# A change to a kernel

A Trainium2 kernel in raw Bass. Each change is traced through the code before it is run; then its result is given, and at the end why.

## The inputs

From the reference program:

~~~python
kernel_name = 'mk_adaln_ffn_d1_seqx_r8_3a8685'
~~~

The reference program's inputs, by name, type and shape:

~~~text
x: float32 [32, 32, 512]
itok_B_0_23: int32 [32]
L0_cond_W: float32 [512, 512]
L0_cond_b: float32 [512]
L0_cond_lora_As: float32 [32, 512, 16]
L0_cond_lora_Bs: float32 [32, 16, 512]
L0_ffn_router_w: float32 [512, 16]
L0_ffn_router_b: float32 [16]
L0_ffn_router_bias: float32 [16]
L0_ffn_ew1: float32 [16, 512, 128]
L0_ffn_eb1: float32 [16, 128]
L0_ffn_ew2: float32 [16, 512, 128]
L0_ffn_eb2: float32 [16, 128]
L0_ffn_ew3: float32 [16, 128, 512]
L0_ffn_eb3: float32 [16, 512]
L0_ffn_sw1: float32 [512, 256]
L0_ffn_sb1: float32 [256]
L0_ffn_sw2: float32 [512, 256]
L0_ffn_sb2: float32 [256]
L0_ffn_sw3: float32 [256, 512]
L0_ffn_sb3: float32 [512]
~~~

## The kernel

This version passes the check below. Parts that the changes do not touch are left out, as marked.

~~~python
from contextlib import ExitStack
import concourse.bass as bass
from concourse import mybir
F32 = mybir.dt.float32
F32R = mybir.dt.float32r
I32 = mybir.dt.int32
U32 = mybir.dt.uint32
BF16 = mybir.dt.bfloat16
ALU = mybir.AluOpType
ACT = mybir.ActivationFunctionType
AX = mybir.AxisListType
P = 128
SEQS, SEQ_LEN, DIM = 32, 32, 512
T = SEQS * SEQ_LEN
TILES = T // P
KC = DIM // P
SLOTS, RANK = 32, 16
LORA_SCALE = 32 / RANK
SEQ_PER_GROUP = P // RANK
COLS, QUARTER = 32, P // 32
GROUPS_L = SEQS * RANK // P
GT = T // GROUPS_L
E, INTER, SHARED = 16, 128, 256
GROUPS, PER_GROUP, LIM, K = 4, 4, 2, 2
PAIRS = 4
TOP = 8
BLOCKS = (K * T + E * (P - 1)) // P
FULL = K * T // P
BPAD = 32
W12 = KC * 2 * INTER
IC = SHARED // P
HALF = T // 2
XCHUNKS = GROUPS_L + 1
WARM_UP = 10
LOW_ON_PE = (5, 6, 7)
STACK = 96
BIG = 3.0e38
UNROLL = 4
AHEAD = UNROLL + 2
XT_RING = 4
EXPERTS_PER_LOAD = 4
ARENA_KIB = 180
LOOP_END = BLOCKS - BLOCKS % UNROLL
DRAINED = BLOCKS - LOOP_END
Y_RING = UNROLL
LOOP_AT, LEFT_AT, LOW_AT = range(BPAD, BPAD + 3)
STORED_AT = BPAD + 4
LOW_STORED_AT = STORED_AT + TILES // 2 * Y_RING
LOW_BLOCKS = (K * T - T) // P
UPPER_W12 = E // 2 * W12
STAGES = TILES // 2 + 1
assert E // 2 == TILES == 2 * GROUPS_L
assert K <= LIM and 2 * PAIRS == TILES and P == 1 << 7
assert LOOP_END == 28 and DRAINED == UNROLL - 1 == 3 and FULL % UNROLL == 0
def program(nc, x, xT, seq_slot, condWT, cond_b, lora, router_w, router_b, router_bias,
            w12, b12, w3, b3s, sw12, sb12, sw3, out):
    xt_rows = nc.dram_tensor("xt_rows", (T, DIM), F32, kind="Internal").ap()
    y_rows = nc.dram_tensor("y_rows", (K * T + BLOCKS * P, DIM), F32, kind="Internal").ap()
    with ExitStack() as ctx:
        def sb(name, shape, dt=F32):
            return ctx.enter_context(nc.sbuf_tensor(name, shape, dt))
        def sem(name):
            return ctx.enter_context(nc.semaphore(name))
        bank = [ctx.enter_context(nc.psum_tensor(f"bank{i}", [P, 512], F32)) for i in range(8)]
        rw_raw = sb("rw_raw", [P, KC, E])
        rw_split = sb("rw_split", [P, KC, 2, E], F32R)
        b3s_raw = sb("b3s_raw", [STACK, DIM])
        b3s_split = sb("b3s_split", [STACK, DIM], F32R)
        condb_sb = sb("condb_sb", [P, DIM])
        rbias_sb = sb("rbias_sb", [P, E])
        sb12_sb = sb("sb12_sb", [P, 2, IC])
        b12_sb = sb("b12_sb", [P, E * 2])
        b12_now = sb("b12_now", [P, 2, 2])
# ... lines 74 to 84 left out
        def at(kib, name, shape, dt=F32):
            return nc.alloc_sbuf_tensor_at(name, shape, dt, offset=arena_at + kib * 1024)
        xT_split = [(at(32 + 8 * g, f"xT_h{g}", [P, 2, KC, P], F32R), at(36 + 8 * g, f"xT_l{g}", [P, 2, KC, P], F32R))
                    for g in range(GROUPS_L)]
# ... lines 89 to 91 left out
        condW_split = at(64, "condW_h", [P, KC, DIM], F32R), at(72, "condW_l", [P, KC, DIM], F32R)
# ... lines 93 to 100 left out
        x_sb = at(112, "x_sb", [P, TILES, DIM])
# ... lines 102 to 107 left out
        sw3_split = at(148, "sw3_h", [P, IC, DIM], F32R), at(144, "sw3_l", [P, IC, DIM], F32R)
# ... lines 109 to 116 left out
        hsT_split = at(152, "hsT_h", [P, IC, T], F32R), at(160, "hsT_l", [P, IC, T], F32R)
# ... lines 118 to 129 left out
        cols = sb("cols", [P, BPAD])
# ... lines 131 to 134 left out
        both = sb("both", [P, E])
# ... lines 136 to 147 left out
        val = sb("val", [P, K, TILES])
# ... lines 149 to 153 left out
        gateT = sb("gateT", [STACK, T], F32R)
# ... lines 155 to 192 left out
        sw12_in, experts_in = sem("sw12_in"), sem("experts_in")
        lora_in = [sem(f"lora_in{g}") for g in range(GROUPS_L)]
        condW_hi, condW_done, rw_hi, rw_done = sem("condW_hi"), sem("condW_done"), sem("rw_hi"), sem("rw_done")
        xT_hi, xT_done, sw12_hi, sw12_done = sem("xT_hi"), sem("xT_done"), sem("sw12_hi"), sem("sw12_done")
        loraA_copied, both_ready, xt_whole, loraB_hi, loraB_done = (
            sem("loraA_copied"), sem("both_ready"), sem("xt_whole"), sem("loraB_hi"), sem("loraB_done"))
# ... lines 199 to 206 left out
        logits_done, shifted, exp_done, dve_step = sem("logits_done"), sem("shifted"), sem("exp_done"), sem("dve_step")
# ... lines 208 to 221 left out
            sem("w12_ready"))
        b12_ready = sem("b12_ready")
        y_done, y_copied = sem("y_done"), sem("y_copied")
        y_scattered = [sem(f"y_scattered{s}") for s in range(Y_RING)]
        shared_done = sem("shared_done")
        diag_ready = sem("diag_ready")
        low_in = sem("low_in")
        high_in = [sem(f"high_in{n}") for n in range(TILES // 2)]
        acc_done, out_stored = sem("acc_done"), sem("out_stored")
        def xT_place(g):
            return xT_raw2 if g == 2 else xT_raw[:, g % 3]
        def xt_place(i):
            return xt_ring[i % XT_RING // 2][:, i % 2, :]
        def y_place(s):
            return y_ring[s % Y_RING // 2][:, s % 2, :]
        def stored(eng, at, least):
            return [eng.value_load(eid[0:1, at + s:at + s + 1], min_val=16 * least // Y_RING,
                                   max_val=16 * -(-BLOCKS // Y_RING)) for s in range(Y_RING)]
        def cond_bank(i):
            return bank[(0, 1, 7)[i % 3]]
        def hidden_bank(u, m):
            return bank[((7, 0), (2, 3), (1, 5), (7, 6))[u][m]]
        def gate_bank(s):
            return bank[2 + s % 2]
        def up_bank(s):
            return bank[(7, 4)[s % 2]]
        def shared_bank(i):
            return bank[(7, 0, 1, 2, 3, 4, 5, 6)[i]]
        def low_tiles(first, i, n=1):
            return low_sb[:, bass.ds(first + i * DIM, n * DIM)]
        def low_at(eng):
            return eng.value_load(eid[0:1, LOW_AT:LOW_AT + 1], min_val=0, max_val=UPPER_W12)
        def last_group(eng):
            return eng.value_load(eid[0:1, LOOP_AT:LOOP_AT + 1], min_val=FULL - UNROLL, max_val=LOOP_END - UNROLL)
        def blocks_left(eng):
            return eng.value_load(eid[0:1, LEFT_AT:LEFT_AT + 1], min_val=0, max_val=DRAINED)
        def each_group(eng, first, top, group):
            with eng.Fori(first, FULL, UNROLL) as b:
                group(b)
            with eng.If(top >= FULL):
                with eng.Fori(FULL, LOOP_END, UNROLL) as b:
                    with eng.If(b < top + UNROLL):
                        group(b)
        def drained(eng, left, drain):
            for n in range(1, DRAINED + 1):
                with eng.If(left == n):
                    drain(n)
        def load_experts(eng, first, last, w_sb, w):
            n, width = min(EXPERTS_PER_LOAD, last - first), w.shape[-1]
            for e in range(first, last, n):
                eng.dma_start(w_sb[:, e * width:(e + n) * width].rearrange("p (e c) -> p e c", e=n),
                              w[e:e + n].rearrange("e p c -> p e c")).then_inc(experts_in, 16)
        def xT_chunk(c):
            return (0, slice(c, c + 1)) if c < 2 else (c - 1, slice(0, 2))
        block = ctx.enter_context(nc.Block())
        @block.sync
        def _(sp):
            def load_xT(c):
                g, tiles = xT_chunk(c)
                if c == 4:
                    sp.wait_ge(xT_done, 2)
                    sp.wait_ge(lh_done, 1)
                sp.dma_start(xT_place(g)[:, tiles],
                             xT.rearrange("(g i) p k t -> g p i k t", i=2)[g][:, tiles]).then_inc(xT_in[c], 16)
            load_xT(0)
            sp.dma_start(slot_i[:], seq_slot).then_inc(seq_in, 16)
            load_xT(1)
            sp.dma_start(condW_raw[:, 3, :], condWT[3]).then_inc(condW_in[3], 16)
            load_xT(2)
            sp.dma_start(condb_sb[:], cond_b.partition_broadcast(P)).then_inc(small_in, 16)
            sp.dma_start(rw_raw[:], router_w).then_inc(small_in, 16)
            sp.dma_start(rb_col[:], router_b).then_inc(small_in, 16)
            sp.dma_start(rbias_sb[:], router_bias.partition_broadcast(P)).then_inc(small_in, 16)
            sp.dma_start(sb12_sb[:], sb12).then_inc(small_in, 16)
            sp.dma_start(b12_sb[:], b12).then_inc(small_in, 16)
            sp.dma_start(b3s_raw[:], b3s).then_inc(b3s_in, 16)
            load_xT(3)
            sp.wait_ge(condW_done, KC)
            sp.dma_start(sw12_raw[:], sw12).then_inc(sw12_in, 16)
            sp.dma_start(sw3_raw[:], sw3).then_inc(sw3_in, 16)
            load_xT(4)
            for i in range(TILES):
                sp.wait_ge(xt_ready, i + 1)
                sp.dma_start(xt_rows[i * P:(i + 1) * P, :], xt_place(i)).then_inc(xt_stored[i % XT_RING], 16)
                if i % 2 == 1:
                    sp.wait_ge(cond_done, i + 1)
                    load_experts(sp, E // 2 + i - 1, E // 2 + i + 1, w12_sb, w12)
            sp.wait_ge(sw12_done, 2)
            sp.wait_ge(xT_done, XCHUNKS)
            load_experts(sp, 0, E, w3_sb, w3)
            sp.wait_ge(sh_up_done, 2 * IC)
            sp.wait_ge(low_known, 1)
            first = low_at(sp)
            low_counts = stored(sp, LOW_STORED_AT, LOW_BLOCKS)
            counts = [stored(sp, STORED_AT + n * Y_RING, LOW_BLOCKS) for n in range(TILES // 2)]
            for i in range(TILES):
                sp.wait_ge(y_copied, UNROLL + i)
                sp.dma_start(x_sb[:, i, :], x[i * P:(i + 1) * P, :]).then_inc(x_in, 16)
            by_tile = y_rows[0:K * T, :].rearrange("(k i p) d -> k p i d", k=K, p=P)
            for s in range(Y_RING):
                sp.wait_ge(y_scattered[s], low_counts[s])
                sp.sem_inc(low_stored, 1)
            sp.wait_ge(low_stored, Y_RING)
            for n in range(TILES // 2):
                sp.dma_start(low_tiles(first, 2 * n, 2).rearrange("p (i d) -> p i d", i=2), by_tile[0][:, 2 * n:2 * n + 2]
                             ).then_inc(low_in, 16)
            for n in range(TILES // 2):
                for s in range(Y_RING):
                    sp.wait_ge(y_scattered[s], counts[n][s])
                    sp.sem_inc(rows_stored[n], 1)
                sp.wait_ge(rows_stored[n], Y_RING)
                sp.dma_start(low_tiles(first, TILES + 2 * n, 2).rearrange("p (i d) -> p i d", i=2),
                             by_tile[1][:, 2 * n:2 * n + 2]).then_inc(high_in[n], 16)
            for n in range(TILES):
                sp.wait_ge(acc_done, n + 1)
                sp.dma_start(out[n * P:(n + 1) * P, :], x_sb[:, n, :]).then_inc(out_stored, 16)
            sp.wait_ge(out_stored, 16 * TILES)
        @block.gpsimd
        def _(pool):
            pool.iota(part_i[:], pattern=[[0, 1]], base=0, channel_multiplier=1).then_inc(consts_ready, 1)
            pool.iota(cols_i[:], pattern=[[1, P]], base=0, channel_multiplier=0).then_inc(consts_ready, 1)
            pool.iota(slot_no_i[:], pattern=[[P, BPAD]], base=0, channel_multiplier=1).then_inc(consts_ready, 1)
            pool.memset(ident[:], 0.0).then_inc(pool_step, 1)
            pool.memset(lmask[:], LORA_SCALE).then_inc(pool_step, 1)
            pool.memset(ones[:], 1.0).then_inc(pool_step, 1)
            pool.memset(tri16[:], 1.0).then_inc(pool_step, 1)
            pool.memset(tmp[:], 0.0).then_inc(pool_step, 1)
            pool.wait_ge(pool_step, 5)
            pool.affine_select(out=ident[:], in_=ident[:], compare_op=ALU.not_equal, fill=1.0, base=0,
                               pattern=[[-1, P]], channel_multiplier=1).then_inc(consts_ready, 1)
            pool.affine_select(out=lmask[:], in_=lmask[:], compare_op=ALU.is_ge, fill=0.0, base=0,
                               pattern=[[-RANK, SEQ_PER_GROUP], [0, SEQ_LEN]],
                               channel_multiplier=1).then_inc(pool_step, 1)
            pool.wait_ge(pool_step, 6)
            pool.affine_select(out=lmask[:], in_=lmask[:], compare_op=ALU.is_ge, fill=0.0, base=RANK - 1,
# ... lines 357 to 360 left out
            def gather_lora(g):
                if g >= 2:
                    pool.wait_ge(loraA_turned, g - 1)
                    pool.wait_ge(loraB_done, g - 1)
                pool.indirect_dma_start(lora_raw[:, g % 2, :], None, lora,
                                        bass.IndirectOffsetOnAxis(ap=lora_row[:, g:g + 1], axis=0)).then_inc(lora_in[g], 16)
            pool.wait_ge(lora_row_ready, 1)
            gather_lora(0)
# ... lines 369 to 387 left out
            def gather(b):
                if b >= 4:
                    pool.wait_ge(xg_turned, b - 3)
                pool.indirect_dma_start(xg_sb[:, b % 4, :], None, xt_rows,
                                        bass.IndirectOffsetOnAxis(ap=slot_tok[:, b:b + 1], axis=0)
                                        ).then_inc(gathered[b % 4], 16)
            def scatter(b):
                pool.wait_ge(y_copied, b + 1)
                pool.indirect_dma_start(y_rows, bass.IndirectOffsetOnAxis(ap=slot_row[:, b:b + 1], axis=0),
                                        y_place(b), None).then_inc(y_scattered[b % Y_RING], 16)
            def group(g):
                for b in range(g * UNROLL, (g + 1) * UNROLL):
                    if b + AHEAD < BPAD:
                        gather(b + AHEAD)
                    scatter(b)
# ... lines 403 to 420 left out
        def _(act):
            def hi_xT(c):
                g, tiles = xT_chunk(c)
                act.wait_ge(xT_in[c], 16)
                act.copy(xT_split[g][0][:, tiles], xT_place(g)[:, tiles]).then_inc(xT_hi, 1)
            def hi_condW(k):
                act.wait_ge(condW_in[k], 16)
                act.copy(condW_split[0][:, k, :], condW_raw[:, k, :]).then_inc(condW_hi, 1)
            def hi_lora(g):
                act.wait_ge(loraA_turned, g + 1)
                if g >= 1:
                    act.wait_ge(lh_done, g)
                act.copy(loraA_sb[:], bank[5][:].rearrange("p (k r) -> p k r", k=KC)).then_inc(loraA_copied, 1)
                if g >= 2:
                    act.wait_ge(cond_done, 2 * g - 2)
                act.copy(loraB_split[0][:, g % 2], lora_raw[:, g % 2, DIM:2 * DIM]).then_inc(loraB_hi, 1)
            def hi_lhT(g):
                act.wait_ge(lh_masked, g + 1)
                if g >= 1:
                    act.wait_ge(cond_done, 2 * g)
                act.copy(lhT_split[0][:, 0:P], lhT_sb[:, 0:P]).then_inc(lhT_hi, 1)
            def hi_xtT(i):
                act.wait_ge(xt_turned, i + 1)
                n, t = i * P // HALF, i * P % HALF
                if i >= 2:
                    act.wait_ge(lgT_done, i // 2)
                    act.wait_ge(xtT_done, i - 1)
                act.copy(xtT_whole[i % 2][:], bank[2 + i % 2][:].rearrange("p (k t) -> p k t", k=KC)).then_inc(xt_whole, 1)
                act.wait_ge(xt_whole, i + 1)
                act.copy(xtT_split[n][0][:, :, t:t + P], xtT_whole[i % 2][:]).then_inc(xtT_hi, 1)
            def exps(q):
                tiles = slice(2 * q, 2 * q + 2)
                act.wait_ge(shifted, q + 1)
                act.activation(ex[:, tiles], lgs[:, tiles], ACT.Exp).then_inc(exp_done, 1)
            def copy_lgT(q):
                act.wait_ge(lgT_done, q + 1)
                act.activation(lgT[:], bank[6][:, 0:2 * P], ACT.Identity, bias=rb_col[:, 0:1]).then_inc(lgT_copied, 1)
# ... lines 458 to 460 left out
            act.wait_ge(xT_in[0], 16)
            act.copy(xT_split[0][0][:, 0, 0:KC // 2], xT_raw[:, 0, 0, 0:KC // 2]).then_inc(first_hi, 1)
            act.copy(xT_split[0][0][:, 0, KC // 2:], xT_raw[:, 0, 0, KC // 2:]).then_inc(xT_hi, 1)
            hi_condW(1)
            hi_xT(1)
# ... lines 466 to 493 left out
            def gate_silu(u):
                act.wait_ge(sh_gate_done, u + 1)
                if u >= 2:
                    act.wait_ge(sh_hidden, u - 1)
                act.activation(sg_sb[:, u % 2, :], hidden_bank(u, 0)[:], ACT.Silu,
                               bias=sb12_sb[:, 0, u % IC:u % IC + 1]).then_inc(sh_silu, 1)
            def hi_hs(u):
                act.wait_ge(sh_hidden, u + 1)
                n, c = u // IC, u % IC
                act.copy(hsT_split[0][:, c, n * HALF:(n + 1) * HALF], hsT_sb[:, c, n * HALF:(n + 1) * HALF]).then_inc(hs_hi, 1)
            gate_silu(0)
            gate_silu(1)
# ... lines 506 to 513 left out
            act.wait_ge(sw3_in, 16)
            act.copy(sw3_split[0][:], sw3_raw[:]).then_inc(sw3_hi, 1)
            act.wait_ge(b3s_in, 16)
            act.copy(b3s_split[:], b3s_raw[:]).then_inc(b3s_hi, 1)
            def copy_xgT(b, s):
                act.wait_ge(xg_turned, b + 1)
                act.copy(xgT_sb[:, s % 2], bank[s % 2][:].rearrange("p (k t) -> p k t", k=KC)).then_inc(xgT_copied, 1)
            def expert_of(b):
                return act.value_load(eid[0:1, bass.ds(b, 1)], min_val=0, max_val=E - 1)
            def take_w12(b, s, e):
                if not (isinstance(b, int) and b < 2):
                    act.wait_ge(up_half, b - 1)
                act.copy(w12_now[:, s % 2, :], w12_sb[:, bass.ds(e * W12, W12)]).then_inc(w12_ready, 1)
            def take_b12(b, s, e):
                if not (isinstance(b, int) and b < 2):
                    act.wait_ge(h_ready, b - 1)
                act.copy(b12_now[:, s % 2, :], b12_sb[:, bass.ds(2 * e, 2)]).then_inc(b12_ready, 1)
            def silu(b, s):
                act.wait_ge(b12_ready, b + 1)
                act.wait_ge(gate_half, b + 1)
                act.activation(glT_sb[:, s % 2, :], gate_bank(s)[:, 0:P], ACT.Silu, bias=b12_now[:, s % 2, 0:1]
                               ).then_inc(act_ready, 1)
            def steps(b, s):
                e = expert_of(b + 2)
                copy_xgT(b + 2, s + 2)
                take_w12(b + 2, s + 2, e)
                silu(b + 1, s + 1)
                take_b12(b + 2, s + 2, e)
            act.wait_ge(eid_ready, 1)
            act.wait_ge(experts_in, 16 * ((E + E // 2) // EXPERTS_PER_LOAD + E // 2 // 2))
            act.wait_ge(sh_up_done, IC)
            e = expert_of(0)
            take_w12(0, 0, e)
# ... lines 547 to 550 left out
            take_b12(1, 1, e)
            act.wait_ge(sh_up_done, 2 * IC)
            copy_xgT(0, 0)
            copy_xgT(1, 1)
            for n in range(2):
                act.wait_ge(gateT_done, n + 1)
                act.copy(gateT[:, n * 512:(n + 1) * 512], bank[4 + n][0:STACK, :]).then_inc(gateT_copied, 1)
            silu(0, 0)
            hi_hs(2)
            hi_hs(3)
            top = last_group(act)
            left = blocks_left(act)
            def group(b):
                for s in range(UNROLL):
                    steps(b + s, s)
            def drain(n):
                for s in range(n):
                    if s + 2 < n:
                        e = expert_of(top + (UNROLL + s + 2))
                        copy_xgT(top + (UNROLL + s + 2), s + 2)
                        take_w12(top + (UNROLL + s + 2), s + 2, e)
                    if s + 1 < n:
                        silu(top + (UNROLL + s + 1), s + 1)
                    if s + 2 < n:
                        take_b12(top + (UNROLL + s + 2), s + 2, e)
            each_group(act, 0, top, group)
            drained(act, left, drain)
            for n, i in enumerate(LOW_ON_PE):
                act.activation(diag[:, n, :], ident[:], ACT.Copy, scale=val[:, 0, i:i + 1]).then_inc(diag_ready, 1)
        @block.vector
        def _(dve):
            made = [0]
            def then(ins):
                made[0] += 1
                ins.then_inc(dve_step, 1)
                dve.wait_ge(dve_step, made[0])
            def over_tiles(ap, n=TILES):
                return ap.unsqueeze(1).to_broadcast([P, n, E])
            def over_experts(ap, n=TILES):
                return ap.unsqueeze(2).to_broadcast([P, n, E])
            dve.memset(lhT_sb[:, 0:P], 0.0).then_inc(zeros_ready, 1)
            dve.wait_ge(consts_ready, 3)
            then(dve.tensor_scalar(part16_i[:], part_i[:], RANK - 1, None, ALU.bitwise_and))
            then(dve.tensor_copy(part16[:], part16_i[:]))
            dve.wait_ge(seq_in, 16)
            then(dve.tensor_copy(slot_f[:], slot_i[:]))
            then(dve.tensor_scalar(slot_f2[:], slot_f[:], float(RANK), None, ALU.mult))
            dve.tensor_scalar(lora_row[:], slot_f2[:], part16[:, 0:1], None, ALU.add).then_inc(lora_row_ready, 1)
            def rest(lo, whole, hi, made_sem):
                dve.tensor_tensor(lo, whole, hi.bitcast(F32), ALU.subtract).then_inc(made_sem, 1)
            def lo_condW(k):
                dve.wait_ge(condW_hi, k + 1)
                rest(condW_split[1][:, k, :], condW_raw[:, k, :], condW_split[0][:, k, :], condW_done)
            def lo_xT(c):
                g, tiles = xT_chunk(c)
                hi, lo = xT_split[g]
                dve.wait_ge(xT_hi, c + 1)
                rest(lo[:, tiles], xT_place(g)[:, tiles], hi[:, tiles], xT_done)
            def lo_lora(g):
                dve.wait_ge(loraB_hi, g + 1)
                rest(loraB_split[1][:, g % 2], lora_raw[:, g % 2, DIM:2 * DIM], loraB_split[0][:, g % 2], loraB_done)
            def mask_lh(g):
                dve.wait_ge(lh_done, g + 1)
                halves = "p (h t) -> p h t"
                dve.tensor_tensor(lhT_sb[:, 0:P].rearrange(halves, h=2),
                                  bank[4][:, 0:P // 2].unsqueeze(1).to_broadcast([P, 2, P // 2]),
                                  lmask[:, 0:QUARTER].rearrange("p q r -> p (q r)").rearrange(halves, h=2), ALU.mult
                                  ).then_inc(lh_masked, 1)
                dve.wait_ge(lhT_hi, g + 1)
                rest(lhT_split[1][:, 0:P], lhT_sb[:, 0:P], lhT_split[0][:, 0:P], lhT_done)
            def add_cond(i):
                dve.wait_ge(cond_done, i + 1)
                if i >= XT_RING:
                    dve.wait_ge(xt_stored[i % XT_RING], 16 * (i // XT_RING))
                dve.tensor_tensor(xt_place(i), cond_bank(i)[:], condb_sb[:], ALU.add).then_inc(xt_ready, 1)
            def lo_xtT(i):
                dve.wait_ge(xtT_hi, i + 1)
                n, t = i * P // HALF, i * P % HALF
                rest(xtT_split[n][1][:, :, t:t + P], xtT_whole[i % 2][:], xtT_split[n][0][:, :, t:t + P], xtT_done)
            lg = bank[6][:, 2 * P:3 * P].rearrange("p (i e) -> p i e", e=E)
            def shift_logits(q):
                tiles = slice(2 * q, 2 * q + 2)
                dve.wait_ge(logits_done, q + 1)
                then(dve.tensor_reduce(red[:, tiles], lg[:, tiles], AX.X, ALU.max))
                dve.tensor_tensor(lgs[:, tiles], lg[:, tiles], over_experts(red[:, tiles], 2), ALU.subtract).then_inc(shifted, 1)
# ... lines 636 to 658 left out
            rest(xT_split[0][1][:, 0, 0:KC // 2], xT_raw[:, 0, 0, 0:KC // 2], xT_split[0][0][:, 0, 0:KC // 2], first_done)
            dve.wait_ge(xT_hi, 1)
            rest(xT_split[0][1][:, 0, KC // 2:], xT_raw[:, 0, 0, KC // 2:], xT_split[0][0][:, 0, KC // 2:], xT_done)
            lo_condW(1)
# ... lines 663 to 705 left out
            def hidden(u):
                dve.wait_ge(sh_up_done, u + 1)
                dve.wait_ge(sh_silu, u + 1)
                n, c = u // IC, u % IC
                dve.scalar_tensor_tensor(out=hsT_sb[:, c, n * HALF:(n + 1) * HALF], in0=hidden_bank(u, 1)[:],
                                         scalar=sb12_sb[:, 1, c:c + 1], in1=sg_sb[:, u % 2, :],
                                         op0=ALU.add, op1=ALU.mult).then_inc(sh_hidden, 1)
            dve.wait_ge(consts_ready, 8)
            choose(PAIRS - 2)
# ... lines 715 to 731 left out
            NJ = K * TILES
# ... lines 733 to 773 left out
            LAST, LOW = TILES // 2 - 1, TILES // 2
# ... lines 775 to 790 left out
            def times_up(b, s):
                dve.wait_ge(up_half, b + 1)
                dve.wait_ge(act_ready, b + 1)
                dve.scalar_tensor_tensor(out=hT_sb[:, s % 2, :], in0=up_bank(s)[:, 0:P], scalar=b12_now[:, s % 2, 1:2],
                                         in1=glT_sb[:, s % 2, :], op0=ALU.add, op1=ALU.mult).then_inc(h_ready, 1)
            def copy_y(b, s):
                dve.wait_ge(y_done, b + 1)
                if not (isinstance(b, int) and b < Y_RING):
                    dve.wait_ge(y_scattered[s % Y_RING], (b - s % Y_RING) * (16 // Y_RING))
                dve.tensor_copy(y_place(s), bank[5 + s % 2][:]).then_inc(y_copied, 1)
            times_up(0, 0)
            def rest_hs(u):
                dve.wait_ge(hs_hi, u + 1)
                n, c = u // IC, u % IC
                unit = (slice(None), c, slice(n * HALF, (n + 1) * HALF))
                rest(hsT_split[1][unit], hsT_sb[unit], hsT_split[0][unit], hs_done)
            def rest_sw3(c):
                dve.wait_ge(sw3_hi, 1)
                rest(sw3_split[1][:, c, :], sw3_raw[:, c, :], sw3_split[0][:, c, :], sw3_done)
            def rest_b3s():
                dve.wait_ge(b3s_hi, 1)
                dve.tensor_tensor(b3s_split[32:64, :], b3s_raw[32:64, :], b3s_split[32:64, :].bitcast(F32), ALU.subtract
                                  ).then_inc(b3s_done, 1)
            for b in range(2 * UNROLL):
# ... lines 815 to 827 left out
                if b == 6:
                    first = low_at(dve)
            def group(b):
                for s in range(UNROLL):
                    times_up(b + (s + 1), s + 1)
                    copy_y(b + s, s)
            def drain(n):
                for s in range(n):
                    if s + 1 < n:
                        times_up(top + (UNROLL + s + 1), s + 1)
                    copy_y(top + (UNROLL + s), s)
            each_group(dve, 2 * UNROLL, top, group)
            drained(dve, left, drain)
            dve.wait_ge(x_in, 16 * TILES)
            added = {}
            def add(i, ins):
                made[0] += 1
                added[i] = made[0]
                ins.then_inc(dve_step, 1)
            def add_low(i):
                add(i, dve.scalar_tensor_tensor(out=x_sb[:, i, :], in0=low_tiles(first, i), scalar=val[:, 0, i:i + 1],
                                                in1=x_sb[:, i, :], op0=ALU.mult, op1=ALU.add))
            def add_high(i):
                dve.wait_ge(high_in[i // 2], 16)
                if i in added:
                    dve.wait_ge(dve_step, added[i])
                add(i, dve.scalar_tensor_tensor(out=x_sb[:, i, :], in0=low_tiles(first, TILES + i), scalar=val[:, 1, i:i + 1],
                                                in1=x_sb[:, i, :], op0=ALU.mult, op1=ALU.add))
            def add_shared(i):
                dve.wait_ge(shared_done, i + 1)
                dve.wait_ge(dve_step, added[i])
                dve.tensor_tensor(x_sb[:, i, :], x_sb[:, i, :], shared_bank(i)[:], ALU.add).then_inc(acc_done, 1)
            dve.wait_ge(low_in, 16 * TILES // 2)
            add_low(0)
            add_low(1)
            add_high(0)
            add_high(1)
            add_shared(0)
            add_low(2)
            add_shared(1)
            add_high(2)
            add_low(3)
            add_shared(2)
            add_high(3)
            add_low(4)
            add_shared(3)
            add_high(4)
            add_high(5)
            add_shared(4)
            add_high(6)
            add_shared(5)
            add_high(7)
            add_shared(6)
            add_shared(7)
        @block.tensor
        def _(pe):
            def product(out, a, b, start, stop):
                for n, (p, q) in enumerate(((0, 0), (0, 1), (1, 0))):
                    mm = pe.matmul(out, a[p], b[q], start=(start and n == 0), stop=(stop and n == 2))
                return mm
            def xT_tile(k, i):
                return [part[:, i % 2, k, :] for part in xT_split[i // 2]]
            def cond_w_first():
                w_hi, w_lo = (part[:, 0, :] for part in condW_split)
                x_hi, x_lo = xT_tile(0, 0)
                pe.wait_ge(condW_hi, 1)
                pe.wait_ge(first_hi, 1)
                pe.matmul(cond_bank(0)[:], x_hi, w_hi, start=True, stop=False)
                pe.wait_ge(condW_done, 1)
                pe.matmul(cond_bank(0)[:], x_hi, w_lo, start=False, stop=False)
                pe.wait_ge(first_done, 1)
                pe.matmul(cond_bank(0)[:], x_lo, w_hi, start=False, stop=False)
            def cond_w(i, first, last):
                if i == 0 and first == KC // 2:
                    pe.wait_ge(xT_done, 1)
                if first == 0:
                    pe.wait_ge(xT_done, i + 1 if i < 2 else i // 2 + 2)
                    if i >= 3:
                        pe.wait_ge(xt_ready, i - 2)
                for k in range(first, last):
                    if i == 0:
                        pe.wait_ge(condW_done, k + 1)
                    product(cond_bank(i)[:], xT_tile(k, i), [part[:, k, :] for part in condW_split],
                            start=(k == 0), stop=False)
            def turn_lora(g):
                pe.wait_ge(lora_in[g], 16)
                for k in range(KC):
                    mm = pe.transpose(bank[5][:, k * P:(k + 1) * P], lora_raw[:, g % 2, k * P:(k + 1) * P], ident[:])
                mm.then_inc(loraA_turned, 1)
            def lora_h(g):
                pe.wait_ge(loraA_copied, g + 1)
                if g == 0:
                    pe.wait_ge(xT_in[0], 16)
                pe.wait_ge(xT_in[g + 1], 16)
                for k in range(KC):
                    for c in range(QUARTER):
                        cols, t = slice(c * COLS, (c + 1) * COLS), c % 2 * P // 2
                        mm = pe.matmul(bank[4][cols, 0:P // 2], loraA_sb[:, k, cols],
                                       xT_place(g)[:, c // 2, k, t:t + P // 2], start=(k == 0), stop=(k == KC - 1))
                mm.then_inc(lh_done, 1)
            def cond_lora(g):
                pe.wait_ge(lhT_done, g + 1)
                pe.wait_ge(loraB_done, g + 1)
                for n, (p, q) in enumerate(((0, 0), (0, 1), (1, 0))):
                    for i in range(2 * g, 2 * g + 2):
                        rows = slice(i % 2 * P // 2, (i % 2 + 1) * P // 2)
                        mm = pe.matmul(cond_bank(i)[:], lhT_split[p][rows, 0:P], loraB_split[q][rows, g % 2, :],
                                       start=False, stop=(n == 2))
                        if n == 2:
                            mm.then_inc(cond_done, 1)
            def turn_xt(i):
                pe.wait_ge(xt_ready, i + 1)
                if i >= 2:
                    pe.wait_ge(xt_whole, i - 1)
                for k in range(KC):
                    mm = pe.transpose(bank[2 + i % 2][:, k * P:(k + 1) * P], xt_place(i)[:, k * P:(k + 1) * P], ident[:])
                mm.then_inc(xt_turned, 1)
            def logits_turned(q):
                pe.wait_ge(xt_whole, 2 * q + 2)
                if q >= 1:
                    pe.wait_ge(shifted, q)
                for i in range(2):
                    for k in range(KC):
                        mm = pe.matmul(bank[6][k * COLS:(k + 1) * COLS, i * P:(i + 1) * P],
                                       rw_split[:, k].rearrange("p m e -> p (m e)").bitcast(F32), xtT_whole[i][:, k, :],
                                       start=True, stop=True)
                mm.then_inc(lgT_done, 1)
            def logits(q):
                if q == 0:
                    pe.wait_ge(both_ready, 1)
                pe.wait_ge(lgT_copied, q + 1)
                for i in range(2 * q, 2 * q + 2):
                    mm = pe.matmul(bank[6][:, 2 * P + i * E:2 * P + (i + 1) * E], lgT[:, (i % 2) * P:(i % 2 + 1) * P],
                                   both[:], start=True, stop=True)
                mm.then_inc(logits_done, 1)
            def shared_up(u, parts=(0, 1), first=0, last=KC):
                n, c = u // IC, u % IC
                if first == 0:
                    pe.wait_ge(xtT_done, (n + 1) * TILES // 2)
                if u == 3 and first == 0 and parts[0] == 0:
                    pe.wait_ge(sh_hidden, 1)
                for m in parts:
                    if u == 3 and m == 1:
                        pe.wait_ge(slot_tok_ready, 1)
                    for k in range(first, last):
                        mm = product(hidden_bank(u, m)[:], [part[:, m, k, c * P:(c + 1) * P] for part in sw12_split],
                                     [part[:, k, :] for part in xtT_split[n]], start=(k == 0), stop=(k == KC - 1))
                    if last == KC:
                        mm.then_inc((sh_gate_done, sh_up_done)[m], 1)
            pe.wait_ge(zeros_ready, 1)
            for _ in range(WARM_UP):
                pe.matmul(bank[7][:, 0:P], lhT_sb[:, 0:P], lhT_sb[:, 0:P], start=True, stop=True)
            cond_w_first()
            cond_w(0, 1, KC // 2)
            cond_w(1, 0, KC // 2)
            cond_w(0, KC // 2, KC)
            cond_w(1, KC // 2, KC)
            pe.wait_ge(consts_ready, 4)
            turn_lora(0)
            cond_w(2, 0, KC // 2)
            lora_h(0)
            for i in range(TILES):
                g = i // 2 + 1
                if i == 0:
                    cond_w(2, KC // 2, KC)
                if i % 2 == 0:
                    cond_lora(i // 2)
                if 0 < i < TILES - 2:
                    cond_w(i + 2, KC // 2, KC)
                if i == TILES - 2:
                    pe.wait_ge(sw12_done, 2)
                if i >= TILES - 2:
                    shared_up(0, (0,), (i - TILES + 2) * KC // 2, (i - TILES + 3) * KC // 2)
                if i % 2 == 0 and i >= 2:
                    logits_turned((i - 2) // 2)
                if i % 2 == 0 and g < GROUPS_L:
                    turn_lora(g)
                if i % 2 == 1 and g < GROUPS_L:
                    lora_h(g)
                turn_xt(i)
                if i + 3 < TILES:
                    cond_w(i + 3, 0, KC // 2)
                if i == 1:
                    pe.wait_ge(rw_done, 1)
                if i % 2 == 0 and i >= 2:
                    logits((i - 2) // 2)
            shared_up(0, (1,), 0, KC // 2)
# ... lines 1015 to 1024 left out
            mm.then_inc(counts_done, 1)
            pe.matmul(bank[4][:, 0:P], upper_b[:], chosen[:].rearrange("p i e -> p (i e)"), start=True, stop=False)
            for i in range(TILES - 1):
                n = TILES - 1 - i
                mm = pe.matmul(bank[4][:, (i + 1) * E:P], ones_b[:], chosen[:, i, :].unsqueeze(1).to_broadcast([P, n, E]),
                               start=False, stop=(i == TILES - 2))
            mm.then_inc(ranks_done, 1)
            shared_up(1, (1,))
# ... lines 1033 to 1044 left out
            def turn_xg(b, s):
                pe.wait_ge(gathered[s % 4], ((b - s % 4) + 4) * 4)
                for k in range(KC):
                    mm = pe.transpose(bank[s % 2][:, k * P:(k + 1) * P], xg_sb[:, s % 4, k * P:(k + 1) * P], ident[:])
                mm.then_inc(xg_turned, 1)
            def expert_of(b):
                return pe.value_load(eid[0:1, bass.ds(b, 1)], min_val=0, max_val=E - 1)
            def up(b, s):
                pe.wait_ge(xgT_copied, b + 1)
                pe.wait_ge(w12_ready, b + 1)
                if isinstance(b, int) and b == 0:
                    pe.wait_ge(sh_silu, 4)
                if isinstance(b, int) and b == 1:
                    pe.wait_ge(gateT_copied, 1)
                for m, (half, half_done) in enumerate(((gate_bank(s), gate_half), (up_bank(s), up_half))):
                    for k in range(KC):
                        mm = pe.matmul(half[:, 0:P], w12_now[:, s % 2, (2 * k + m) * INTER:(2 * k + m + 1) * INTER],
                                       xgT_sb[:, s % 2, k, :], start=(k == 0), stop=(k == KC - 1))
                    mm.then_inc(half_done, 1)
            def down(b, s):
                e = expert_of(b)
                pe.wait_ge(h_ready, b + 1)
                if isinstance(b, int) and b < 2:
                    pe.wait_ge((gateT_copied, sh_hidden)[b], (2, 4)[b])
                else:
                    pe.wait_ge(y_copied, b - 1)
                pe.matmul(bank[5 + s % 2][:], hT_sb[:, s % 2, :], w3_sb[:, bass.ds(e * DIM, DIM)],
                          start=True, stop=True).then_inc(y_done, 1)
            def steps(b, s):
                turn_xg(b + 2, s + 2)
                up(b + 1, s + 1)
                down(b, s)
# ... lines 1077 to 1088 left out
            for b in range(UNROLL):
# ... lines 1090 to 1094 left out
                if b == 2:
                    pe.wait_ge(low_known, 1)
                    first = low_at(pe)
            def group(b):
                for s in range(UNROLL):
                    steps(b + s, s)
            def drain(n):
                for s in range(n):
                    b = top + (UNROLL + s)
                    if s + 2 < n:
                        turn_xg(b + 2, s + 2)
                    if s + 1 < n:
                        up(b + 1, s + 1)
                    down(b, s)
            each_group(pe, UNROLL, top, group)
            drained(pe, left, drain)
            pe.wait_ge(xgT_copied, top + (UNROLL + 2))
            pe.sem_inc(ahead_read, 1)
            pe.wait_ge(h_ready, top + (UNROLL + 1))
            pe.sem_inc(ahead_read, 1)
            pe.wait_ge(ahead_read, 2)
            pe.wait_ge(sw3_done, IC)
            pe.wait_ge(hs_done, 2 * IC)
            pe.wait_ge(b3s_done, 1)
            for i in range(TILES):
                if shared_bank(i) in (bank[5], bank[6]):
                    pe.wait_ge(acc_done, 1)
                for c in range(IC):
                    product(shared_bank(i)[:], [part[:, c, i * P:(i + 1) * P] for part in hsT_split],
                            [part[:, c, :] for part in sw3_split], start=(c == 0), stop=False)
                mm = pe.matmul(shared_bank(i)[:], gateT[:, i * P:(i + 1) * P], b3s_split[:], start=False,
                               stop=(i not in LOW_ON_PE))
                if i in LOW_ON_PE:
                    n = LOW_ON_PE.index(i)
                    pe.wait_ge(diag_ready, n + 1)
                    pe.wait_ge(low_in, 16 * TILES // 2)
                    mm = pe.matmul(shared_bank(i)[:], diag[:, n, :], low_tiles(first, i), start=False, stop=True)
                mm.then_inc(shared_done, 1)
def kernel(x, itok_B_0_23, L0_cond_W, L0_cond_b, L0_cond_lora_As, L0_cond_lora_Bs, L0_ffn_router_w,
           L0_ffn_router_b, L0_ffn_router_bias, L0_ffn_ew1, L0_ffn_eb1, L0_ffn_ew2, L0_ffn_eb2, L0_ffn_ew3,
           L0_ffn_eb3, L0_ffn_sw1, L0_ffn_sb1, L0_ffn_sw2, L0_ffn_sb2, L0_ffn_sw3, L0_ffn_sb3):
    import numpy as np
    import concourse.bacc as bacc
    from concourse.bass_utils import run_bass_kernel_spmd
    def chunks(w):
        w = np.asarray(w)
        return w.reshape(-1, P, w.shape[-1]).transpose(1, 0, 2)
    xf = np.asarray(x).reshape(T, DIM)
    w12 = np.concatenate([np.asarray(L0_ffn_ew1), np.asarray(L0_ffn_ew2)], axis=-1)
    w12 = w12.reshape(E, KC, P, 2 * INTER).transpose(0, 2, 1, 3).reshape(E, P, W12)
    b3s = np.concatenate([np.asarray(L0_ffn_eb3), np.asarray(L0_ffn_sb3)[None]], axis=0)
    b3s = np.tile(np.pad(b3s, ((0, 32 - E - 1), (0, 0))), (3, 1))
    laid = {
        "x": xf,
        "xT": xf.reshape(TILES, P, KC, P).transpose(0, 3, 2, 1),
        "seq_slot": np.repeat(np.asarray(itok_B_0_23), RANK).reshape(GROUPS_L, P).T,
        "condWT": np.asarray(L0_cond_W).T.reshape(KC, P, DIM),
        "cond_b": np.asarray(L0_cond_b),
        "lora": np.concatenate([np.asarray(L0_cond_lora_As).transpose(0, 2, 1),
                                np.asarray(L0_cond_lora_Bs)], axis=-1).reshape(SLOTS * RANK, 2 * DIM),
        "router_w": chunks(L0_ffn_router_w),
        "router_b": np.concatenate([np.asarray(L0_ffn_router_b), np.zeros(P - E, np.float32)])[:, None],
        "router_bias": np.asarray(L0_ffn_router_bias),
        "w12": w12,
        "b12": np.stack([np.asarray(L0_ffn_eb1).T, np.asarray(L0_ffn_eb2).T], axis=-1).reshape(P, 2 * E),
        "w3": np.asarray(L0_ffn_ew3),
        "b3s": b3s,
        "sw12": np.stack([chunks(L0_ffn_sw1), chunks(L0_ffn_sw2)], axis=1),
        "sb12": np.stack([np.asarray(L0_ffn_sb1).reshape(IC, P).T, np.asarray(L0_ffn_sb2).reshape(IC, P).T], axis=1),
        "sw3": chunks(L0_ffn_sw3),
    }
    nc = bacc.Bacc("TRN2", target_bir_lowering=False, num_devices=1)
    arrays, args = {}, []
    for name, a in laid.items():
        a = np.ascontiguousarray(a)
        arrays[f"in_{name}"] = a
        args.append(nc.dram_tensor(f"in_{name}", a.shape, mybir.dt.from_np(a.dtype), kind="ExternalInput").ap())
    args.append(nc.dram_tensor("out_0", (T, DIM), F32, kind="ExternalOutput").ap())
    program(nc, *args)
    r = run_bass_kernel_spmd(nc, [arrays], core_ids=[0])
    return r.results[0]["out_0"].reshape(SEQS, SEQ_LEN, DIM)
~~~

## The check

Each version is built for the chip and then run in the instruction-level simulator with its race detector on. The run must end, and the outputs must be finite and agree with the reference within bounds. A version can fail by a data race, a semaphore race, a deadlock, NaN or inf, wrong values, a read of memory that it has not written, or a refusal by the build. The simulator fills memory that was never written with NaN and refuses most reads of bytes that still belong to an earlier tile.

## Change 1, to the kernel above

~~~diff
--- before.py
+++ after.py
@@ -32,7 +32,8 @@
 HALF = T // 2
 XCHUNKS = GROUPS_L + 1
 WARM_UP = 10
-LOW_ON_PE = (5, 6, 7)
+LOW_ON_PE = (5, 6)
+HALVES = (slice(0, DIM // 2), slice(DIM // 2, DIM))
 STACK = 96
 BIG = 3.0e38
 UNROLL = 4
@@ -237,6 +238,8 @@
         def stored(eng, at, least):
             return [eng.value_load(eid[0:1, at + s:at + s + 1], min_val=16 * least // Y_RING,
                                    max_val=16 * -(-BLOCKS // Y_RING)) for s in range(Y_RING)]
+        def sums(i):
+            return x_sb[:, i, :]
         def cond_bank(i):
             return bank[(0, 1, 7)[i % 3]]
         def hidden_bank(u, m):
@@ -295,6 +298,7 @@
             sp.dma_start(sb12_sb[:], sb12).then_inc(small_in, 16)
             sp.dma_start(b12_sb[:], b12).then_inc(small_in, 16)
             sp.dma_start(b3s_raw[:], b3s).then_inc(b3s_in, 16)
+            sp.wait_ge(lora_in[0], 16)
             load_xT(3)
             sp.wait_ge(condW_done, KC)
             sp.dma_start(sw12_raw[:], sw12).then_inc(sw12_in, 16)
@@ -332,10 +336,7 @@
                 sp.wait_ge(rows_stored[n], Y_RING)
                 sp.dma_start(low_tiles(first, TILES + 2 * n, 2).rearrange("p (i d) -> p i d", i=2),
                              by_tile[1][:, 2 * n:2 * n + 2]).then_inc(high_in[n], 16)
-            for n in range(TILES):
-                sp.wait_ge(acc_done, n + 1)
-                sp.dma_start(out[n * P:(n + 1) * P, :], x_sb[:, n, :]).then_inc(out_stored, 16)
-            sp.wait_ge(out_stored, 16 * TILES)
+            sp.wait_ge(out_stored, 16 * (TILES + 1))
         @block.gpsimd
         def _(pool):
             pool.iota(part_i[:], pattern=[[0, 1]], base=0, channel_multiplier=1).then_inc(consts_ready, 1)
@@ -577,6 +578,12 @@
             drained(act, left, drain)
             for n, i in enumerate(LOW_ON_PE):
                 act.activation(diag[:, n, :], ident[:], ACT.Copy, scale=val[:, 0, i:i + 1]).then_inc(diag_ready, 1)
+            for n in range(TILES - 1):
+                act.wait_ge(acc_done, n + 1)
+                act.dma_start(out[n * P:(n + 1) * P, :], sums(n)).then_inc(out_stored, 16)
+            for h, cols in enumerate(HALVES):
+                act.wait_ge(acc_done, TILES + h)
+                act.dma_start(out[T - P:T, cols], sums(TILES - 1)[:, cols]).then_inc(out_stored, 16)
         @block.vector
         def _(dve):
             made = [0]
@@ -845,18 +852,18 @@
                 added[i] = made[0]
                 ins.then_inc(dve_step, 1)
             def add_low(i):
-                add(i, dve.scalar_tensor_tensor(out=x_sb[:, i, :], in0=low_tiles(first, i), scalar=val[:, 0, i:i + 1],
-                                                in1=x_sb[:, i, :], op0=ALU.mult, op1=ALU.add))
+                add(i, dve.scalar_tensor_tensor(out=sums(i), in0=low_tiles(first, i), scalar=val[:, 0, i:i + 1],
+                                                in1=sums(i), op0=ALU.mult, op1=ALU.add))
             def add_high(i):
                 dve.wait_ge(high_in[i // 2], 16)
                 if i in added:
                     dve.wait_ge(dve_step, added[i])
-                add(i, dve.scalar_tensor_tensor(out=x_sb[:, i, :], in0=low_tiles(first, TILES + i), scalar=val[:, 1, i:i + 1],
-                                                in1=x_sb[:, i, :], op0=ALU.mult, op1=ALU.add))
-            def add_shared(i):
-                dve.wait_ge(shared_done, i + 1)
+                add(i, dve.scalar_tensor_tensor(out=sums(i), in0=low_tiles(first, TILES + i), scalar=val[:, 1, i:i + 1],
+                                                in1=sums(i), op0=ALU.mult, op1=ALU.add))
+            def add_shared(i, where=slice(0, DIM), half=0):
+                dve.wait_ge(shared_done, i + 1 + half)
                 dve.wait_ge(dve_step, added[i])
-                dve.tensor_tensor(x_sb[:, i, :], x_sb[:, i, :], shared_bank(i)[:], ALU.add).then_inc(acc_done, 1)
+                dve.tensor_tensor(sums(i)[:, where], sums(i)[:, where], shared_bank(0 if half else i)[:, where], ALU.add).then_inc(acc_done, 1)
             dve.wait_ge(low_in, 16 * TILES // 2)
             add_low(0)
             add_low(1)
@@ -872,13 +879,15 @@
             add_low(4)
             add_shared(3)
             add_high(4)
+            add_low(7)
+            add_shared(4)
             add_high(5)
-            add_shared(4)
-            add_high(6)
             add_shared(5)
             add_high(7)
+            add_high(6)
             add_shared(6)
-            add_shared(7)
+            for h, half in enumerate(HALVES):
+                add_shared(TILES - 1, half, h)
         @block.tensor
         def _(pe):
             def product(out, a, b, start, stop):
@@ -897,6 +906,16 @@
                 pe.matmul(cond_bank(0)[:], x_hi, w_lo, start=False, stop=False)
                 pe.wait_ge(first_done, 1)
                 pe.matmul(cond_bank(0)[:], x_lo, w_hi, start=False, stop=False)
+            def cond_w_second():
+                x_hi, x_lo = ([part[:, 1, k, :] for k in range(KC // 2)] for part in xT_split[0])
+                w_hi, w_lo = ([part[:, k, :] for k in range(KC // 2)] for part in condW_split)
+                pe.wait_ge(xT_hi, 2)
+                for k in range(KC // 2):
+                    pe.matmul(cond_bank(1)[:], x_hi[k], w_hi[k], start=(k == 0), stop=False)
+                    pe.matmul(cond_bank(1)[:], x_hi[k], w_lo[k], start=False, stop=False)
+                pe.wait_ge(xT_done, 2)
+                for k in range(KC // 2):
+                    pe.matmul(cond_bank(1)[:], x_lo[k], w_hi[k], start=False, stop=False)
             def cond_w(i, first, last):
                 if i == 0 and first == KC // 2:
                     pe.wait_ge(xT_done, 1)
@@ -979,7 +998,7 @@
                 pe.matmul(bank[7][:, 0:P], lhT_sb[:, 0:P], lhT_sb[:, 0:P], start=True, stop=True)
             cond_w_first()
             cond_w(0, 1, KC // 2)
-            cond_w(1, 0, KC // 2)
+            cond_w_second()
             cond_w(0, KC // 2, KC)
             cond_w(1, KC // 2, KC)
             pe.wait_ge(consts_ready, 4)
@@ -1116,20 +1135,28 @@
             pe.wait_ge(sw3_done, IC)
             pe.wait_ge(hs_done, 2 * IC)
             pe.wait_ge(b3s_done, 1)
-            for i in range(TILES):
+            def sum_bank(i, cols):
+                return shared_bank(0 if cols == HALVES[1] else i)[:, cols]
+            def shared_down(i, cols, fresh=True):
+                for c in range(IC):
+                    product(sum_bank(i, cols), [part[:, c, i * P:(i + 1) * P] for part in hsT_split],
+                            [part[:, c, cols] for part in sw3_split], start=(fresh and c == 0), stop=False)
+            def expert_bias(i, cols, last=True):
+                return pe.matmul(sum_bank(i, cols), gateT[:, i * P:(i + 1) * P], b3s_split[:, cols], start=False, stop=last)
+            for i in range(TILES - 1):
                 if shared_bank(i) in (bank[5], bank[6]):
                     pe.wait_ge(acc_done, 1)
-                for c in range(IC):
-                    product(shared_bank(i)[:], [part[:, c, i * P:(i + 1) * P] for part in hsT_split],
-                            [part[:, c, :] for part in sw3_split], start=(c == 0), stop=False)
-                mm = pe.matmul(shared_bank(i)[:], gateT[:, i * P:(i + 1) * P], b3s_split[:], start=False,
-                               stop=(i not in LOW_ON_PE))
+                shared_down(i, slice(0, DIM))
+                mm = expert_bias(i, slice(0, DIM), last=(i not in LOW_ON_PE))
                 if i in LOW_ON_PE:
                     n = LOW_ON_PE.index(i)
                     pe.wait_ge(diag_ready, n + 1)
                     pe.wait_ge(low_in, 16 * TILES // 2)
                     mm = pe.matmul(shared_bank(i)[:], diag[:, n, :], low_tiles(first, i), start=False, stop=True)
                 mm.then_inc(shared_done, 1)
+            for cols in HALVES:
+                shared_down(TILES - 1, cols)
+                expert_bias(TILES - 1, cols).then_inc(shared_done, 1)
 def kernel(x, itok_B_0_23, L0_cond_W, L0_cond_b, L0_cond_lora_As, L0_cond_lora_Bs, L0_ffn_router_w,
            L0_ffn_router_b, L0_ffn_router_bias, L0_ffn_ew1, L0_ffn_eb1, L0_ffn_ew2, L0_ffn_eb2, L0_ffn_ew3,
            L0_ffn_eb3, L0_ffn_sw1, L0_ffn_sb1, L0_ffn_sw2, L0_ffn_sb2, L0_ffn_sw3, L0_ffn_sb3):
~~~

### Trace

1. Hunks in order.
 - Constants: `LOW_ON_PE` goes from (5, 6, 7) to (5, 6), and `HALVES` = columns 0:256 and 256:512.
 - `sums(i)` is a name for `x_sb[:, i, :]`.
 - sync: new `sp.wait_ge(lora_in[0], 16)` before `load_xT(3)`.
 - sync: the output stores are removed, and the last wait is now `16 * (TILES + 1)`.
 - scalar: seven full stores and two half stores of `sums`, waiting on `acc_done` and incrementing `out_stored`.
 - vector: `add_shared` gets `where` and `half`. Order changes, `add_low(7)` is new, and tile 7 is added in two halves.
 - tensor: `cond_w_second` replaces `cond_w(1, 0, KC // 2)` (bank 1; `xT_hi`, `xT_done`).
 - tensor: the last loop covers tiles 0..6. Tile 7 is computed in two halves, bank 6 and bank 7, with two increments of `shared_done`.

2. `lora_in[0]` on sync. Could this wait close a cycle? The increment comes from `gather_lora(0)`, which waits for `lora_row_ready`. The vector queue makes that after `zeros_ready`, `consts_ready` 3 and `seq_in` 16. The first three consts increments are the iotas at the top of gpsimd. `seq_in` comes from a load that sync issues after `load_xT(0)`, ahead of the new wait. gpsimd's lines between (357 to 360) are left out; the printed ones before them wait only on `pool_step`, which gpsimd itself makes. Nothing printed on this chain needs `load_xT(3)`. `lora_in[0]` has one increment source, one DMA of 16, so waits of 16 by both sync and tensor are met by the same full count. Closed.

3. `cond_w_second`, data. It reads `xT_split[0]` parts at `[:, 1, k, :]`, k = 0, 1, so tile 1, and `condW_split` parts at k = 0, 1. Who has written the high part? `xT_hi` becomes 1 by `act.copy(xT_split[0][0][:, 0, KC // 2:], ...)`; the first half of tile 0 increments `first_hi` instead. It becomes 2 by `hi_xT(1)`, where `xT_chunk(1)` = (0, slice(1, 2)), which is tile 1. ScalarE is strict FIFO by the Trainium skill's PSUM page, so 2 means chunk 1. The high products wait for exactly that.

4. The low part: `xT_done` 1 is the rest of tile 0 and 2 is `lo_xT(1)`, which matches `pe.wait_ge(xT_done, 2)`. The weights: the preceding `cond_w(0, 1, KC // 2)` runs k = 1 and waits `condW_done` 2. `lo_condW(k)` itself waits `condW_hi` k + 1, so both parts of k = 0 and 1 are there. Nothing unwritten is read.

5. Accumulation in bank 1. Matmul 1 has start True (k = 0, hi·hi). Then come hi·lo at k = 0, hi·hi and hi·lo at k = 1, lo·hi at k = 0 and k = 1: six products, the same six as `product` gave, with one start. Bank 0 still has an open group, but it is another bank, so its written-bits are untouched. `cond_w(1, 2, 4)` follows with start False, and `cond_lora(0)` ends the group. The generator expressions unpack into two lists each, as each split is a pair. Order of sums changes only rounding.

6. Vector additions by tile. Low: `add_low` for 0, 1, 2, 3, 4 and now 7; tensor adds 5 and 6 through `diag`. All eight tiles once. High: 0, 1, 2, 3, 4, 5, 7, 6, each once. Shared: 0, 1, ..., 6, then 7 in halves. Tile 7: `add_low(7)` sets `added[7]`, `add_high(7)` waits for it and replaces it, and both halves wait for the new number. Tile 6: `add_high(6)` comes before `add_shared(6)`. `low_in` has 4 loads of 16 = 64 and the wait is 64, so `low_tiles(first, 7)` has landed. Values are complete.

7. Shared counts. Tensor increments `shared_done` seven times for 0..6, then twice: 9. The vector queue waits i + 1 for 0..6, then 7 + 1 + 0 = 8 and 7 + 1 + 1 = 9. The banks on the reader's side: half 0 reads `shared_bank(7)` = bank 6, columns 0:256; half 1 reads `shared_bank(0)` = bank 7, columns 256:512. On the writer's side `cols == HALVES[1]` compares slices by value: slice(0, 512) and slice(0, 256) differ from it, slice(256, 512) equals it. So tiles 0..6 use their own banks in full, and tile 7 writes bank 6 at 0:256 and bank 7 at 256:512. Both sides agree.

8. Is bank 7 free when tile 7's second half starts? Tile 0's sum was there, read by `add_shared(0)`, the first `acc_done` increment. At i = 6, `shared_bank(6)` is bank 5, so tensor waits `acc_done` 1 before tile 6. Tile 7 comes later on the same queue and needs no further wait for that. Bank 6 held odd `copy_y` results; those reads stand before `add_shared(0)` on the strict-FIFO vector queue, so the same wait covers it, though the loop no longer reaches i = 7. Does start of the second half clear something live? It clears the bits of bank 7, whose columns are no longer used by anyone. Half 0 is in bank 6, so the vector read of half 0 and the tensor writes of half 1 are in different banks. The split across banks is what avoids a collision.

9. Could tensor's wait at i = 6 hang? `acc_done` 1 needs `shared_done` 1, `low_in` and `high_in[0]`. Tile 0's result is earlier on tensor; the loads are on sync, which waits on scatter counts. Tile 5 waits `diag_ready` 1, and 6 waits 2; scalar makes exactly two, ahead of its first `acc_done` wait. No cycle.

10. Stores on scalar. `acc_done` gets 7 + 2 = 9 increments in tile order. For n = 0 the wait is 1, n = 3 is 4, n = 6 is 7, then `TILES + h` = 8 and 9. Each store reads a tile whose last write is counted; the half store at 8 reads columns 0:256 while the vector write of 256:512 may run: disjoint. Output rows T - P:T = 896:1024, both halves cover them, and rows 0:896 come from the seven. `out_stored` collects 9 × 16 = 144, and sync waits 16 × 9 = 144, so only the full total is used; sharing one semaphore among these DMAs is harmless. DMAs from SP and ACT are both hardware-generated by the Trainium skill's DMA page, and no cast is made.

11. Names. `for h, cols in enumerate(HALVES)` makes `cols` local to the scalar function, and `for cols in HALVES` does so in tensor's, while an outer tensor is named `cols`. Does either body use the outer one earlier? In the printed lines, none does: `lora_h` binds its own, and `sum_bank` and the rest take it as a parameter. Parts of both bodies are left out, so this stays a small open risk. In vector, `half` is a parameter in `add_shared` and a loop variable outside, without clash.

12. Operands. `b3s_split[:, cols]` is [96, 256] and `gateT` [96, 128]; output [128, 256] stays in one bank. `sw3_split` parts `[:, c, cols]` are [128, 256]. The vector add has one PSUM and one SBUF input. All legal.

13. Weighing: no fault is found in printed lines. The riskiest new access is tile 7's second half written into bank 7 after tile 0; `pe.wait_ge(acc_done, 1)` at i = 6 closes it. The next is the early read of the high part, closed by `pe.wait_ge(xT_hi, 2)`. The forecast is that the version passes, with the unseen use of `cols` as the remaining doubt.

Verdict before the run: it passes the check (chance of passing: 91 in 100).

### Result

The version passed the check. It also gave the right result on a Trainium2 chip.

## Why change 1 passed

A near version failed with a data race:

~~~text
PsumBankConflict: PSUM bank conflict (core 0): DVE READ(bank6) and the earlier PE WRITE(bank6) both use PSUM bank 6, partitions 0-31, and nothing orders them: the earlier instruction is PE instruction #717 and engine DVE is only synchronized with PE instructions through #710.
Prior Instruction I-3589 :  PE Matmult out=[dt.float32@bank6_set+256:[[512, 128], [1, 256]]] in=[dt.float32r@b3s_split_set+256:[[512, 96], [1, 256]], dt.float32r@gateT_set+896:[[1024, 96], [1, 128]]] start_tensor_calc=False stop_tensor_calc=True tile_size=(128, 128) tile_position=(0, 0)  update:S[shared_done]++1
[cut]
~~~

From that version to this one:

~~~diff
--- before.py
+++ after.py
@@ -864,5 +864,5 @@
                 dve.wait_ge(shared_done, i + 1 + half)
                 dve.wait_ge(dve_step, added[i])
-                dve.tensor_tensor(sums(i)[:, where], sums(i)[:, where], shared_bank(i)[:, where], ALU.add).then_inc(acc_done, 1)
+                dve.tensor_tensor(sums(i)[:, where], sums(i)[:, where], shared_bank(0 if half else i)[:, where], ALU.add).then_inc(acc_done, 1)
             dve.wait_ge(low_in, 16 * TILES // 2)
             add_low(0)
@@ -1136,10 +1136,12 @@
             pe.wait_ge(hs_done, 2 * IC)
             pe.wait_ge(b3s_done, 1)
+            def sum_bank(i, cols):
+                return shared_bank(0 if cols == HALVES[1] else i)[:, cols]
             def shared_down(i, cols, fresh=True):
                 for c in range(IC):
-                    product(shared_bank(i)[:, cols], [part[:, c, i * P:(i + 1) * P] for part in hsT_split],
+                    product(sum_bank(i, cols), [part[:, c, i * P:(i + 1) * P] for part in hsT_split],
                             [part[:, c, cols] for part in sw3_split], start=(fresh and c == 0), stop=False)
             def expert_bias(i, cols, last=True):
-                return pe.matmul(shared_bank(i)[:, cols], gateT[:, i * P:(i + 1) * P], b3s_split[:, cols], start=False, stop=last)
+                return pe.matmul(sum_bank(i, cols), gateT[:, i * P:(i + 1) * P], b3s_split[:, cols], start=False, stop=last)
             for i in range(TILES - 1):
                 if shared_bank(i) in (bank[5], bank[6]):
~~~

The weakest place is tile 7's two halves. `add_shared(7, HALVES[0], 0)` waits only for `shared_done` 8, while tensor goes straight on to the second half. `sum_bank` returns `shared_bank(0)`, bank 7, for `HALVES[1]`. The reader's `shared_bank(0 if half else i)` matches it, so the vector read of bank 6 never meets those writes.

The near version used `shared_bank(i)` on both sides, so both halves lay in bank 6. Its message names PE #717, writing `bank6_set+256` with `gateT_set+896`: the second half's expert bias. The second half is six products and one bias, 7 matmuls, so #710 is the first half's bias, the point that wait 8 reaches. The vector read is likely the first half's add; its instruction is cut from the message. Columns 0:256 and 256:512 are disjoint, but the rule is by bank and partitions: the message applies it, and the Trainium skill's PSUM page says disjoint columns still collide.

Reusing bank 7 is safe because tile 6 sits in bank 5 and makes tensor `pe.wait_ge(acc_done, 1)`; the first `acc_done` is tile 0's add out of bank 7. The same wait frees bank 6, as every `copy_y` precedes that add. The near version on a chip: not run.

The trace in hindsight. The forecast was right. Step 8 decided it: it named the vector read of half 0 against the tensor writes of half 1, and gave the split across banks 6 and 7 as what avoids a collision; step 7 showed that writer and reader agree, with `shared_done` 8 and 9. Recounted: `acc_done` reaches 7 + 2 = 9, `out_stored` 9 × 16 = 144, and `cond_w_second` issues six products. Step 11 left open an earlier use of the outer `cols` in the left-out parts of the scalar and tensor bodies; the build and the pass settle it. Step 2 rested partly on left-out gpsimd lines (357 to 360); the run that ended settles that chain.

To carry over. When one PSUM result is split into column halves so that an engine can read the first while TensorE writes the second, check that the halves lie in different banks, on the writer's and the reader's side alike. Then check which wait frees the bank that the second half borrows.
